# A change to a kernel

A Trainium2 kernel in raw Bass. Each change is traced through the code before it is run; then its result is given, and at the end why.

## The inputs

From the reference program:

~~~python
kernel_name = 'mk_seq_preln_d1_jaxref_r8_4159b4'
~~~

The reference program's inputs, by name, type and shape:

~~~text
L0_attn_x: float32 [8, 256, 256]
L0_attn_log_decay: float32 [16]
L0_attn_Wq: float32 [256, 256]
L0_attn_Wk: float32 [256, 256]
L0_attn_Wv: float32 [256, 256]
L0_attn_Wo: float32 [256, 256]
L0_attn_Wg1: float32 [256, 16]
L0_attn_Wg2: float32 [16, 256]
L0_attn_norm_w: float32 [256]
L0_ffn_router_w: float32 [256, 8]
L0_ffn_gate_w: float32 [8, 256, 512]
L0_ffn_up_w: float32 [8, 256, 512]
L0_ffn_down_w: float32 [8, 512, 256]
~~~

## The kernel

This version passes the check below. Parts that the changes do not touch are left out, as marked.

~~~python
from contextlib import ExitStack
import concourse.bass as bass
from concourse import mybir
ALU = mybir.AluOpType
ACT = mybir.ActivationFunctionType
AX = mybir.AxisListType
F32 = mybir.dt.float32
BF16 = mybir.dt.bfloat16
I32 = mybir.dt.int32
U32 = mybir.dt.uint32
P = 128
EPS = 1e-5
class Tile:
    def __init__(self, pair, half):
        self.pair, self.half = pair, half
    def index(self):
        return self.pair * 2 + self.half
    def later(self, n):
        return Tile(self.pair + (self.half + n) // 2, (self.half + n) % 2)
    def known(self):
        return isinstance(self.pair, int)
def lightning_block(nc, x, log_decay, wq, wk, wv, wo, wg1, wg2, norm_w, router_w, gate_w, up_w, down_w, out):
    B, N, D = x.shape
    H = log_decay.shape[0]
    HD = D // H
    E, _, F = gate_w.shape
    T = B * N // P
    KC = D // P
    FC = F // P
    HPC = P // HD
    SLOTS = T + E - 1
    ROOM = B * N + P
    ROWS = E * ROOM + P
    GU = 2 * KC * F
    EW = GU + FC * D
    REST = D + 2
    ROW = D + REST
    SKIP = 1 << 20
    assert N == 2 * P and D == 2 * P and F == 512 and H * HD == D and HD == 16
    x_rows = x.rearrange("b n d -> (b n) d")
    out_rows = out.rearrange("b n d -> (b n) d")
    sorted_rows = nc.dram_tensor("sorted_rows", (ROWS, ROW), F32, kind="Internal").ap()
    with ExitStack() as ctx:
        def sb(name, shape, dt=F32):
            return ctx.enter_context(nc.sbuf_tensor(name, shape, dt))
        def ps(name):
            return ctx.enter_context(nc.psum_tensor(name, [P, 512], F32))
        sems = {}
        def sem(name):
            if name not in sems:
                sems[name] = ctx.enter_context(nc.semaphore(name))
            return sems[name]
        w_exp = sb("w_exp", [P, E * EW])
        w_qkvg = sb("w_qkvg", [P, KC, 4 * D])
        w_o = sb("w_o", [P, KC, D])
        w_g1T = sb("w_g1T", [HD, D])
        w_g2 = sb("w_g2", [HD, D])
        w_r = sb("w_r", [P, KC, E])
        nw = sb("nw", [P, KC])
# ... lines 60 to 62 left out
        same_head = sb("same_head", [P, P])
        neg_half = sb("neg_half", [P, H])
        parity = sb("parity", [P, 2])
        ld_row = sb("ld_row", [P, H])
        ld_exp = sb("ld_exp", [P, D])
        ld_col = sb("ld_col", [P, KC])
        dist = sb("dist", [P, P])
        ahead = sb("ahead", [P, P])
        behind = sb("behind", [P, 1])
        decay = sb("decay", [P, H, P])
        k_decay = sb("k_decay", [P, D])
        q_decay = sb("q_decay", [P, KC, P])
        desc = sb("desc", [P, E])
        base = sb("base", [P, E])
        pad_row = sb("pad_row", [P, ROW])
        xin = [sb(f"xin{i}", [P, D]) for i in range(2)]
        xn = [sb(f"xn{i}", [P, D]) for i in range(2)]
# ... lines 80 to 84 left out
        qk = [sb(f"qk{i}", [P, 2 * D]) for i in range(2)]
        vx = [sb(f"vx{i}", [P, H // 2, 2, 2 * HD]) for i in range(2)]
        tg = [sb(f"tg{i}", [P, D]) for i in range(2)]
        qkT = [sb(f"qkT{i}", [P, 2 * KC, P]) for i in range(2)]
        q_blocks = [sb(f"q_blocks{i}", [P, KC, HPC, P]) for i in range(2)]
        kd = sb("kd", [P, D])
        qd = sb("qd", [P, KC, P])
# ... lines 92 to 148 left out
        tok_u = [sb(f"tok_u{i}", [P, 1], U32) for i in range(2)]
        xsT = [sb(f"xsT{i}", [P, KC, P]) for i in range(2)]
        hT = [probs[:, FC * i:FC * (i + 1), :] for i in range(2)]
        sg = [probs[:, FC * (i + 2):FC * (i + 3), :].rearrange("p c t -> p (c t)") for i in range(2)]
        hh = [q_blocks[i][:, 0, 0:FC, :].rearrange("p c t -> p (c t)") for i in range(2)]
        yo = [sb(f"yo{i}", [P, D]) for i in range(2)]
        PJ0, PJ1, TR, XT, SC0, SC1, OT, M = [ps(n) for n in ("PJ0", "PJ1", "TR", "XT", "SC0", "SC1", "OT", "M")]
        SC = [SC0, SC1]
        def v_heads(buf, c):
            pairs = HPC // 2
            flat = buf[:, c * pairs:(c + 1) * pairs, :, :].rearrange("p j a b -> p j (a b)")
            both = flat.rearrange("p j (a b) -> p j b a", a=4)[:, :, :, 0:4:3]
            return both.rearrange("p j b a -> p j a b")
        block = ctx.enter_context(nc.Block())
        def ready(eng, name, tile, per=1, extra=0):
            eng.wait_ge(sem(name), tile.index() * per + per + extra)
        def settle(eng):
            eng.sem_inc(sem("waited"), 1)
        def landed(eng, name, tile, n=1):
            eng.wait_ge(sem(f"{name}{tile.half}"), tile.pair * 16 * n + 16 * n)
        def freed(eng, name, tile, back=2, per=1, at=None):
            n = (tile.index() - back) * per + (per if at is None else at)
            if isinstance(n, int) and n <= 0:
                return
            eng.wait_ge(sem(name), n)
        def run_steps(eng, step, lo, hi):
            n = lo
            while n < hi:
                if n == 4:
                    with eng.Fori(2, (T - 2) // 2) as pair:
                        for half in range(2):
                            step(Tile(pair, half), None)
                    n = T - 2
                else:
                    step(Tile(n // 2, n % 2), n)
                    n += 1
        def valid(tile, n, shift):
            return n is None or 0 <= n + shift < T
        def pipeline(eng, parts):
            def step(tile, n):
                for part, shift in parts:
                    if valid(tile, n, shift):
                        part(tile.later(shift))
            run_steps(eng, step, -2, T + 2)
        def expert_pipeline(eng, parts):
            def step(s, n):
                for part, shift in parts:
                    if n is None or 0 <= n + shift < SLOTS:
                        part(s.later(shift))
            for n in range(-1, 4):
                step(Tile(n // 2, n % 2), n)
            with eng.Fori(2, (SLOTS - 1) // 2) as pair:
                step(Tile(pair, 0), None)
                step(Tile(pair, 1), None)
            for n in (SLOTS - 1, SLOTS):
                step(Tile(n // 2, n % 2), n)
        @block.sync
        def _(sp):
            for i, w in enumerate((wq, wk)):
                sp.dma_start(w_qkvg[:, :, i * D:(i + 1) * D], w.rearrange("(c p) e -> p c e", p=P)).then_inc(sem("w_qk_in"), 16)
            def load_x(t):
                freed(sp, "ln1", t)
                sp.dma_start(xin[t.half][:, :], x_rows[bass.ds(t.index() * P, P), :]).then_inc(sem(f"x_in{t.half}"), 16)
            def load_residual(t):
                if not (t.known() and t.index() < 2):
                    sp.wait_ge(sem(f"sorted{t.half}"), t.pair * 16)
                sp.dma_start(pay[t.half][:, D:2 * D], x_rows[bass.ds(t.index() * P, P), :]).then_inc(sem(f"res_in{t.half}"), 16)
            def load_expert(t):
                e = bass.ds(t.pair, 1)
                if t.half == 0:
                    for i, w in enumerate((gate_w, up_w)):
                        sp.dma_start(w_exp[:, bass.ds(t.pair * EW + i * KC * F, KC * F)].rearrange("p (c f) -> p c f", c=KC),
                                     w[e, :, :].rearrange("a (c p) f -> p (a c) f", p=P)).then_inc(sem("w_exp"), 16)
                else:
                    sp.dma_start(w_exp[:, bass.ds(t.pair * EW + GU, FC * D)].rearrange("p (c d) -> p c d", c=FC),
                                 down_w[e, :, :].rearrange("a (c p) d -> p (a c) d", p=P)).then_inc(sem("w_exp"), 16)
            pipeline(sp, [(load_x, 2), (load_residual, -1), (load_expert, 0)])
            sp.wait_ge(sem("pad"), 2)
            sp.wait_ge(sem("fill_row"), 1)
            for e in range(E):
                r = nc.sync.value_load(fill_row[0:1, e:e + 1], min_val=0, max_val=E * ROOM - P)
                sp.dma_start(sorted_rows[bass.ds(r, P), :], pad_row[:, :]).then_inc(sem("filled"), 16)
            sp.wait_ge(sem("filled"), 16 * E)
            sp.wait_ge(sem("spare_filled"), 16)
            sp.wait_ge(sem("sorted0"), 16 * (T // 2))
            sp.wait_ge(sem("sorted1"), 16 * (T // 2))
            sp.wait_ge(sem("slot_row"), 1)
            def row_of(s):
                return nc.sync.value_load(slot_row[0:1, bass.ds(s.index(), 1)], min_val=0, max_val=E * ROOM)
            def load_xs(s):
                r = row_of(s)
                freed(sp, "xsT_ps", s)
                sp.dma_start(xs[s.half][:, :], sorted_rows[bass.ds(r, P), 0:D]).then_inc(sem(f"xs_in{s.half}"), 16)
            def load_rest(s):
                r = row_of(s)
                freed(sp, "yo", s)
                sp.dma_start(rest[s.half][:, :], sorted_rows[bass.ds(r, P), D:ROW]).then_inc(sem(f"rest_in{s.half}"), 16)
            expert_pipeline(sp, [(load_xs, 1), (load_rest, -1)])
        @block.gpsimd
        def _(pool):
            pool.dma_start(ld_row[:, :], log_decay.rearrange("(a h) -> a h", a=1).broadcast_to([P, H])).then_inc(sem("ld_in"), 16)
            nc.gpsimd.memset(ident[:], 0.0).then_inc(sem("zeroed"), 1)
            pool.wait_ge(sem("zeroed"), 1)
            nc.gpsimd.affine_select(out=ident[:], in_=ident[:], compare_op=ALU.not_equal, fill=1.0, base=0,
                                    pattern=[[-1, P]], channel_multiplier=1).then_inc(sem("ident"), 1)
            for i in range(2):
                nc.gpsimd.memset(q_blocks[i][:], 0.0).then_inc(sem("q_zeroed"), 1)
                nc.gpsimd.memset(vx[i][:], 0.0).then_inc(sem("v_zeroed"), 1)
            nc.gpsimd.iota(dist[:], pattern=[[1, P]], base=0, channel_multiplier=-1,
                           allow_small_or_imprecise_dtypes=True).then_inc(sem("dist"), 1)
            nc.gpsimd.iota(ahead[:], pattern=[[1, P]], base=1, channel_multiplier=0,
                           allow_small_or_imprecise_dtypes=True).then_inc(sem("dist"), 1)
            nc.gpsimd.iota(behind[:], pattern=[[0, 1]], base=P - 1, channel_multiplier=-1,
                           allow_small_or_imprecise_dtypes=True).then_inc(sem("dist"), 1)
            pool.wait_ge(sem("dist"), 1)
            nc.gpsimd.tensor_scalar(dist[:], dist[:], 0.0, None, ALU.max).then_inc(sem("dist"), 1)
            nc.gpsimd.memset(same_head[:], 1.0).then_inc(sem("sh"), 1)
            blocks = same_head[:].rearrange("p (h d) -> p h d", d=HD)
            pool.wait_ge(sem("sh"), 1)
            nc.gpsimd.affine_select(out=blocks, in_=blocks, compare_op=ALU.is_ge, fill=0.0, base=0,
                                    pattern=[[-HD, HPC], [0, HD]], channel_multiplier=1).then_inc(sem("sh"), 1)
            pool.wait_ge(sem("sh"), 2)
            nc.gpsimd.affine_select(out=blocks, in_=blocks, compare_op=ALU.is_ge, fill=0.0, base=HD - 1,
                                    pattern=[[HD, HPC], [0, HD]], channel_multiplier=-1).then_inc(sem("sh"), 1)
            nc.gpsimd.memset(neg_half[:], -0.5).then_inc(sem("neg_half"), 1)
            nc.gpsimd.memset(ones_bf[:], 1.0).then_inc(sem("ones"), 1)
            pool.wait_ge(sem("ones"), 1)
            nc.gpsimd.affine_select(out=upper[:], in_=ones_bf[:], compare_op=ALU.is_gt, fill=0.0, base=0,
                                    pattern=[[1, P]], channel_multiplier=-1).then_inc(sem("ones"), 1)
            nc.gpsimd.memset(seen[:], 0.0).then_inc(sem("ones"), 1)
            nc.gpsimd.iota(desc[:], pattern=[[-1, E]], base=E, channel_multiplier=0,
                           allow_small_or_imprecise_dtypes=True).then_inc(sem("ones"), 1)
            nc.gpsimd.iota(base[:], pattern=[[ROOM, E]], base=0, channel_multiplier=0,
                           allow_small_or_imprecise_dtypes=True).then_inc(sem("ones"), 1)
            nc.gpsimd.iota(tok[:], pattern=[[0, 1]], base=0, channel_multiplier=1).then_inc(sem("tok"), 1)
            nc.gpsimd.iota(steps[:], pattern=[[0, E], [P, T]], base=0, channel_multiplier=0,
                           allow_small_or_imprecise_dtypes=True).then_inc(sem("consts"), 1)
            nc.gpsimd.memset(zero_row[:], 0.0).then_inc(sem("consts"), 1)
            nc.gpsimd.iota(slot_no[:], pattern=[[1, SLOTS], [0, E]], base=0, channel_multiplier=0,
                           allow_small_or_imprecise_dtypes=True).then_inc(sem("consts"), 1)
            nc.gpsimd.iota(woff_e[:], pattern=[[EW, E]], base=0, channel_multiplier=0,
                           allow_small_or_imprecise_dtypes=True).then_inc(sem("consts"), 1)
            nc.gpsimd.memset(pad_row[:, 0:ROW - 1], 0.0).then_inc(sem("pad"), 1)
            nc.gpsimd.memset(pad_row[:, ROW - 1:ROW].bitcast(I32), SKIP).then_inc(sem("pad"), 1)
            pool.wait_ge(sem("decay_exp"), H)
            nc.gpsimd.affine_select(out=decay[:], in_=decay[:], compare_op=ALU.is_ge, fill=0.0, base=0,
                                    pattern=[[0, H], [1, P]], channel_multiplier=-1).then_inc(sem("decay"), 1)
            pool.wait_ge(sem("pad"), 2)
            pool.dma_start(sorted_rows[E * ROOM:ROWS, :], pad_row[:, :]).then_inc(sem("spare_filled"), 16)
            def decays(t):
                if t.half == 0:
                    ready(pool, "qk_silu", t)
                    pool.wait_ge(sem("k_decay"), 1)
                    if not (t.known() and t.index() == 0):
                        pool.wait_ge(sem("state_ps"), t.pair)
                    nc.gpsimd.tensor_tensor(kd[:], qk[0][:, D:2 * D], k_decay[:], ALU.mult).then_inc(sem("kd"), 1)
                else:
                    ready(pool, "qkT", t)
                    pool.wait_ge(sem("q_decay"), KC)
                    if not (t.known() and t.index() == 1):
                        freed(pool, "pv", t, per=4)
                    nc.gpsimd.tensor_tensor(qd[:], qkT[1][:, 0:KC, :], q_decay[:], ALU.mult).then_inc(sem("qd"), 1)
            def inverse_root(t, dst, mid, src, scale, eps, name):
                nc.gpsimd.tensor_scalar(mid, src, scale, eps, ALU.mult, ALU.add).then_inc(sem(name + "_sum"), 1)
                ready(pool, name + "_sum", t)
                settle(pool)
                nc.gpsimd.tensor_tensor(dst, mid, neg_half[:, 0:dst.shape[1]], ALU.pow).then_inc(sem(name), 1)
            def ln1_root(t):
                ready(pool, "ln1_mv", t)
                freed(pool, "ln1", t)
                settle(pool)
                inverse_root(t, rs1[t.half][:], ve1[t.half][:], mv1[t.half][:, 1:2], 1.0, EPS, "ln1_rs")
            def ln2_root(t):
                ready(pool, "ln2_mv", t)
                freed(pool, "x2n", t)
                settle(pool)
                inverse_root(t, rs2[t.half][:], ve2[t.half][:], mv2[t.half][:, 1:2], 1.0, EPS, "ln2_rs")
            def sort(t):
                if t.known() and t.index() < 2:
                    pool.wait_ge(sem("tok"), 1)
                else:
                    pool.wait_ge(sem(f"sorted{t.half}"), t.pair * 16)
                    ready(pool, "tok", t)
                settle(pool)
                nc.gpsimd.tensor_copy(pay[t.half][:, ROW - 1:ROW].bitcast(I32), tok[:]).then_inc(sem("tok_in"), 1)
                ready(pool, "tok_in", t)
                settle(pool)
                nc.gpsimd.tensor_scalar(tok[:], tok[:], float(P), None, ALU.add).then_inc(sem("tok"), 1)
                ready(pool, "pos", t)
                settle(pool)
                pool.indirect_dma_start(out=sorted_rows, out_offset=bass.IndirectOffsetOnAxis(ap=pos[t.half][:, 0:1], axis=0),
                                        in_=pay[t.half][:, :], in_offset=None).then_inc(sem(f"sorted{t.half}"), 16)
            pool.wait_ge(sem("neg_half"), 1)
            pipeline(pool, [(ln1_root, 2), (decays, 1), (sort, -2), (ln2_root, -1)])
            def store(s):
                ready(pool, "yo", s)
                settle(pool)
                pool.indirect_dma_start(out=out_rows, out_offset=bass.IndirectOffsetOnAxis(ap=tok_u[s.half][:, 0:1], axis=0),
                                        in_=yo[s.half][:, :], in_offset=None, bounds_check=B * N - 1,
                                        oob_is_err=False).then_inc(sem(f"stored{s.half}"), 16)
            with pool.Fori(0, SLOTS // 2) as pair:
                store(Tile(pair, 0))
                store(Tile(pair, 1))
            store(Tile(SLOTS // 2, 0))
            pool.wait_ge(sem("stored0"), 16 * (SLOTS // 2 + 1))
            pool.wait_ge(sem("stored1"), 16 * (SLOTS // 2))
        @block.scalar
        def _(act):
            with nc.allow_non_contiguous_dma("4,096 numbers, once"):
                act.dma_start(w_g1T[:, :], wg1.rearrange("d k -> k d")).then_inc(sem("w_g12_in"), 16)
            act.dma_start(w_g2[:, :], wg2).then_inc(sem("w_g12_in"), 16)
            act.dma_start(w_qkvg[:, :, 2 * D:3 * D], wv.rearrange("(c p) e -> p c e", p=P)).then_inc(sem("w_v_in"), 16)
            act.dma_start(w_o[:, :, :], wo.rearrange("(c p) e -> p c e", p=P)).then_inc(sem("w_o_in"), 16)
            with nc.allow_non_contiguous_dma("256 numbers, once"):
                act.dma_start(nw[:, :], norm_w.rearrange("(c p) -> p c", p=P)).then_inc(sem("w_o_in"), 16)
            act.dma_start(w_r[:, :, :], router_w.rearrange("(c p) e -> p c e", p=P)).then_inc(sem("w_r_in"), 16)
            act.wait_ge(sem("ld_in"), 16)
            act.wait_ge(sem("dist"), 4)
            for h in range(H):
                nc.scalar.activation(decay[:, h, :], dist[:], ACT.Exp, scale=ld_row[:, h:h + 1]).then_inc(sem("decay_exp"), 1)
            nc.scalar.activation(ld_exp[:].rearrange("p (h d) -> p h d", d=HD),
                                 ld_row[:].rearrange("p (h a) -> p h a", a=1).broadcast_to([P, H, HD]), ACT.Copy).then_inc(sem("ld_exp"), 1)
            act.wait_ge(sem("ld_exp"), 1)
            nc.scalar.activation(k_decay[:], ld_exp[:], ACT.Exp, scale=behind[:, 0:1]).then_inc(sem("k_decay"), 1)
            act.wait_ge(sem("w_g_ps"), 1)
            nc.scalar.activation(w_qkvg[:, :, 3 * D:4 * D], M[:, :].rearrange("p (c e) -> p c e", c=KC), ACT.Copy).then_inc(sem("w_g"), 1)
            act.wait_ge(sem("ld_T"), KC)
            for c in range(KC):
                nc.scalar.activation(ld_col[:, c:c + 1], TR[:, c * P:c * P + 1], ACT.Copy).then_inc(sem("ld_col"), 1)
            act.wait_ge(sem("ld_col"), KC)
            for c in range(KC):
                nc.scalar.activation(q_decay[:, c, :], ahead[:], ACT.Exp, scale=ld_col[:, c:c + 1]).then_inc(sem("q_decay"), 1)
            def xT_out(t):
                ready(act, "xT_ps", t)
                freed(act, "vg_ps", t)
                nc.scalar.activation(xT[t.half][:].rearrange("p c t -> p (c t)"), XT[:, 0:D], ACT.Copy).then_inc(sem("xT"), 1)
            def oT_out(t):
                ready(act, "pv", t, 4)
                freed(act, "o_turned", t)
                nc.scalar.activation(oT[t.half][:].rearrange("p c t -> p (c t)"), OT[:, 0:D], ACT.Copy).then_inc(sem("oT"), 1)
            def onT_out(t):
                ready(act, "on_turned", t)
                freed(act, "attn_ps", t)
                nc.scalar.activation(onT[t.half][:].rearrange("p c t -> p (c t)"), XT[:, 0:D], ACT.Copy).then_inc(sem("onT"), 1)
            def qk_silu(t):
                ready(act, "qk_ps", t)
                freed(act, "qkT_ps", t)
                if t.half == 0:
                    if not (t.known() and t.index() == 0):
                        act.wait_ge(sem("kd"), t.pair)
                nc.scalar.activation(qk[t.half][:, :], PJ0[:, :], ACT.Silu).then_inc(sem("qk_silu"), 1)
            def v_silu(t):
                ready(act, "vg_ps", t)
                freed(act, "pv", t, per=4)
                if t.known() and t.index() < 2:
                    act.wait_ge(sem("v_zeroed"), 2)
                for c in range(KC):
                    nc.scalar.activation(v_heads(vx[t.half], c),
                                         PJ1[:, c * P:(c + 1) * P].rearrange("p (j a b) -> p j a b", a=2, b=HD),
                                         ACT.Silu).then_inc(sem("v"), 1)
                freed(act, "og", t)
                nc.scalar.activation(tg[t.half][:], PJ1[:, D:2 * D], ACT.Tanh,
                                     scale=0.5).then_inc(sem("tg"), 1)
            def qkT_out(t):
                ready(act, "qkT_ps", t)
                freed(act, "scored", t, per=4)
                if t.half == 1 and not (t.known() and t.index() == 1):
                    act.wait_ge(sem("qd"), t.pair)
                if t.known() and t.index() == 0:
                    act.wait_ge(sem("parity"), 2)
                if t.known() and t.index() < 2:
                    act.wait_ge(sem("q_zeroed"), 2)
                for j in range(HPC // 2):
                    r = slice(32 * j, 32 * j + 32)
                    for a in range(2):
                        nc.scalar.activation(q_blocks[t.half][r, :, 2 * j + a, :], TR[r, 0:D].rearrange("p (c t) -> p c t", c=KC),
                                             ACT.Copy, scale=parity[r, a:a + 1])
                lo = KC if t.half == 0 else 0
                nc.scalar.activation(qkT[t.half][:, lo:, :].rearrange("p c t -> p (c t)"), TR[:, lo * P:], ACT.Copy).then_inc(sem("qkT"), 1)
            def square(t):
                ready(act, "og", t)
                freed(act, "hsum", t)
                nc.scalar.activation(sq[t.half][:], og[t.half][:], ACT.Square).then_inc(sem("sq"), 1)
            def x2T_out(t):
                ready(act, "x2T_ps", t)
                freed(act, "logits_ps", t)
                nc.scalar.activation(x2T[t.half][:].rearrange("p c t -> p (c t)"), XT[:, D:2 * D], ACT.Copy).then_inc(sem("x2T"), 1)
            def logits_tanh(t):
                ready(act, "logits_ps", t)
                freed(act, "route", t)
                nc.scalar.activation(th[t.half][:], M[:, 0:E], ACT.Tanh, scale=0.5).then_inc(sem("th"), 1)
            pipeline(act, [(oT_out, -1), (xT_out, 1), (square, -1), (qk_silu, 1), (x2T_out, -2), (v_silu, 1),
                           (logits_tanh, -2), (qkT_out, 1), (onT_out, -1)])
            def xsT_out(s):
                ready(act, "xsT_ps", s)
                freed(act, "up_ps", s)
                nc.scalar.activation(xsT[s.half][:].rearrange("p c t -> p (c t)"), XT[:, 0:D], ACT.Copy).then_inc(sem("xsT"), 1)
            def h_silu(s):
                ready(act, "gate2_ps", s)
                freed(act, "hh", s)
                nc.scalar.activation(sg[s.half][:], SC0[:, :], ACT.Silu).then_inc(sem("sg"), 1)
            def hT_out(s):
                ready(act, "hT_ps", s)
                freed(act, "down_ps", s)
                nc.scalar.activation(hT[s.half][:].rearrange("p c t -> p (c t)"), TR[:, :], ACT.Copy).then_inc(sem("hT"), 1)
            expert_pipeline(act, [(hT_out, -1), (h_silu, 0), (xsT_out, 1)])
        @block.vector
        def _(dve):
            dve.wait_ge(sem("w_o_in"), 32)
            for c in range(KC):
                nc.vector.tensor_scalar(w_o[:, c, :], w_o[:, c, :], nw[:, c:c + 1], 3.0 / 8.0, ALU.mult, ALU.mult).then_inc(sem("w_o"), 1)
            def layer_norm(t, src, st, mv, name):
                nc.vector.bn_stats(st[t.half][:], src).then_inc(sem(name + "_st"), 1)
                ready(dve, name + "_st", t)
                settle(dve)
                nc.vector.bn_aggr(mv[t.half][:], st[t.half][:]).then_inc(sem(name + "_mv"), 1)
            def scale_rows(t, src, dst, mv, rs, name, done):
                ready(dve, name + "_rs", t)
                nc.vector.tensor_scalar(dst, src, mv[t.half][:, 0:1], rs[t.half][:, 0:1],
                                        ALU.subtract, ALU.mult).then_inc(sem(done), 1)
            def ln1(t):
                landed(dve, "x_in", t)
                freed(dve, "ln1_rs", t)
                layer_norm(t, xin[t.half][:], st1, mv1, "ln1")
            def ln1_rows(t):
                freed(dve, "xT_ps", t)
                scale_rows(t, xin[t.half][:], xn[t.half][:], mv1, rs1, "ln1", "ln1")
            def gate(t):
                ready(dve, "o_turned", t)
                ready(dve, "tg", t)
                freed(dve, "on", t)
                nc.vector.scalar_tensor_tensor(out=og[t.half][:], in0=tg[t.half][:], scalar=1.0,
                                               in1=M[:, 0:D], op0=ALU.add, op1=ALU.mult).then_inc(sem("og"), 1)
            def apply_decay(g):
                def part(t):
                    dve.wait_ge(sem("scored"), t.index() * 4 + g + 1)
                    freed(dve, "pv", t, back=1, per=4, at=g + 1)
                    if t.known() and t.index() == 0:
                        dve.wait_ge(sem("decay"), 1)
                    nc.vector.tensor_tensor(probs[:, 4 * g:4 * g + 4, :].rearrange("p h c -> p (h c)"), SC[g % 2][:, :],
                                            decay[:, 4 * g:4 * g + 4, :].rearrange("p h c -> p (h c)"), ALU.mult).then_inc(sem("probs"), 1)
                return part
            def state_out(t):
                if t.half == 0:
                    dve.wait_ge(sem("state_ps"), t.pair + 1)
                    if not (t.known() and t.index() == 0):
                        dve.wait_ge(sem("pv"), t.pair * 8)
                    nc.vector.tensor_tensor(state[:], OT[:, D:2 * D].rearrange("p (c e) -> p c e", c=KC),
                                            same_head[:].rearrange("p (a e) -> p a e", a=1).broadcast_to([P, KC, P]),
                                            ALU.mult).then_inc(sem("state"), 1)
            def head_sums(t):
                p = t.half
                ready(dve, "sq", t)
                freed(dve, "hroot", t)
                nc.vector.tensor_reduce(hsum[p][:], sq[p][:].rearrange("p (h d) -> p h d", d=HD), AX.X,
                                        ALU.add).then_inc(sem("hsum"), 1)
                ready(dve, "hsum", t)
                nc.vector.tensor_scalar(hmean[p][:], hsum[p][:], 1.0 / HD, 4 * EPS, ALU.mult, ALU.add).then_inc(sem("hmean"), 1)
                ready(dve, "hmean", t)
                nc.vector.tensor_scalar(hbits[p][:], hmean[p][:].bitcast(U32), 1, None, ALU.logical_shift_right).then_inc(sem("hbits"), 1)
                ready(dve, "hbits", t)
                nc.vector.tensor_scalar(hguess[p][:], hbits[p][:], -1.0, float(0x5F3759DF), ALU.mult, ALU.add).then_inc(sem("hguess"), 1)
            def square_root1(t):
                p = t.half
                ready(dve, "hguess", t)
                y = hguess[p][:].bitcast(F32)
                nc.vector.tensor_tensor(hsq[p][:], y, y, ALU.mult).then_inc(sem("hsq1"), 1)
            def times_mean1(t):
                p = t.half
                ready(dve, "hsq1", t)
                nc.vector.scalar_tensor_tensor(out=hstep[p][:], in0=hsq[p][:], scalar=-0.5, in1=hmean[p][:],
                                               op0=ALU.mult, op1=ALU.mult).then_inc(sem("hstep1"), 1)
            def root1(t):
                p = t.half
                ready(dve, "hstep1", t)
                nc.vector.scalar_tensor_tensor(out=hfirst[p][:], in0=hstep[p][:], scalar=1.5, in1=hguess[p][:].bitcast(F32),
                                               op0=ALU.add, op1=ALU.mult).then_inc(sem("hfirst"), 1)
            def square_root2(t):
                p = t.half
                ready(dve, "hfirst", t)
                nc.vector.tensor_tensor(hsq[p][:], hfirst[p][:], hfirst[p][:], ALU.mult).then_inc(sem("hsq2"), 1)
            def times_mean2(t):
                p = t.half
                ready(dve, "hsq2", t)
                nc.vector.tensor_tensor(hstep[p][:], hsq[p][:], hmean[p][:], ALU.mult).then_inc(sem("hstep2"), 1)
            def polynomial(t):
                p = t.half
                ready(dve, "hstep2", t)
                nc.vector.scalar_tensor_tensor(out=hpoly[p][:], in0=hstep[p][:], scalar=-10.0 / 3.0, in1=hstep[p][:],
                                               op0=ALU.add, op1=ALU.mult).then_inc(sem("hpoly"), 1)
            def root2(t):
                p = t.half
                ready(dve, "hpoly", t)
                freed(dve, "on", t)
                nc.vector.scalar_tensor_tensor(out=hroot[p][:], in0=hpoly[p][:], scalar=5.0, in1=hfirst[p][:],
                                               op0=ALU.add, op1=ALU.mult).then_inc(sem("hroot"), 1)
            def normalise(t):
                ready(dve, "hroot", t)
                freed(dve, "on_turned", t)
                nc.vector.tensor_tensor(on[t.half][:].rearrange("p (h d) -> p h d", d=HD),
                                        og[t.half][:].rearrange("p (h d) -> p h d", d=HD),
                                        hroot[t.half][:].rearrange("p (h a) -> p h a", a=1).broadcast_to([P, H, HD]),
                                        ALU.mult).then_inc(sem("on"), 1)
            def residual_ln2(t):
                ready(dve, "attn_ps", t)
                landed(dve, "res_in", t)
                res = pay[t.half][:, D:2 * D]
                nc.vector.tensor_tensor(res, res, M[:, D:2 * D], ALU.add).then_inc(sem("x1"), 1)
                ready(dve, "x1", t)
                freed(dve, "ln2_rs", t)
                layer_norm(t, res, st2, mv2, "ln2")
            def ln2_rows(t):
                scale_rows(t, pay[t.half][:, D:2 * D], pay[t.half][:, 0:D], mv2, rs2, "ln2", "x2n")
# ... lines 562 to 576 left out
            def place(t):
                p = t.half
                ready(dve, "rank_ps", t)
                nc.vector.tensor_tensor(rank[p][:], M[:, 16:16 + E], base[:], ALU.add).then_inc(sem("rank"), 1)
                nc.vector.tensor_tensor(seen[:], seen[:], mask[p][:], ALU.add).then_inc(sem("seen"), 1)
                ready(dve, "rank", t)
# ... lines 583 to 585 left out
                ready(dve, "posf", t)
                if not (t.known() and t.index() < 2):
                    dve.wait_ge(sem(f"sorted{p}"), t.pair * 16)
                nc.vector.tensor_copy(pos[p][:], posf[p][:]).then_inc(sem("pos"), 1)
            dve.wait_ge(sem("ones"), 5)
            dve.wait_ge(sem("sh"), 3)
            for a in range(2):
                nc.vector.tensor_reduce(parity[:, a:a + 1], same_head[:, HD * a:P:2 * HD], AX.X, ALU.add).then_inc(sem("parity"), 1)
            first_roots = [(square_root1, -1), (times_mean1, -1), (root1, -1)]
            roots = [(square_root2, -1), (times_mean2, -1), (polynomial, -1), (root2, -1)]
            pipeline(dve, [(ln1, 2), (ln2_rows, -2), (gate, -1), (ln1_rows, 2), (apply_decay(0), 0), (head_sums, -1),
                           *first_roots, (apply_decay(1), 0), (state_out, 0), *roots, (apply_decay(2), 0), (choose, -2), (normalise, -1),
                           (apply_decay(3), 0), (place, -2), (residual_ln2, -1)])
            links = [0]
            def link(ins):
                links[0] += 1
                ins.then_inc(sem("table_step"), 1)
                dve.wait_ge(sem("table_step"), links[0])
            dve.wait_ge(sem("counts_ps"), 1)
            dve.wait_ge(sem("consts"), 4)
            link(nc.vector.tensor_copy(cnt[:], M[0:1, 32:32 + E]))
            link(nc.vector.tensor_tensor(fill_f[:], cnt[:], base[0:1, :], ALU.add))
            nc.vector.tensor_copy(fill_row[:], fill_f[:]).then_inc(sem("fill_row"), 1)
            link(nc.vector.tensor_tensor(over[:], cnt[:].rearrange("p (e a) -> p e a", a=1).broadcast_to([1, E, T]), steps[:], ALU.is_gt))
            link(nc.vector.tensor_reduce(need[:], over[:], AX.X, ALU.add))
            link(nc.vector.tensor_tensor_scan(last[:], need[:], zero_row[:], 0.0, ALU.add, ALU.add))
            link(nc.vector.tensor_tensor(first[:], last[:], need[:], ALU.subtract))
            def over_slots(row):
                return row.rearrange("p (a e) -> p a e", a=1).broadcast_to([1, SLOTS, E])
            link(nc.vector.tensor_tensor(t_ge[:], slot_no[:], over_slots(first[:]), ALU.is_ge))
            link(nc.vector.tensor_tensor(t_in[:], slot_no[:], over_slots(last[:]), ALU.is_lt))
            link(nc.vector.tensor_tensor(t_own[:], t_ge[:], t_in[:], ALU.mult))
            link(nc.vector.tensor_tensor(t_row[:], slot_no[:], over_slots(first[:]), ALU.subtract))
            link(nc.vector.tensor_scalar(t_row2[:], t_row[:], float(P), float(-E * ROOM), ALU.mult, ALU.add))
            link(nc.vector.tensor_tensor(t_row[:], t_row2[:], over_slots(base[0:1, :]), ALU.add))
            link(nc.vector.tensor_tensor(t_val[:], t_row[:], t_own[:], ALU.mult))
            link(nc.vector.tensor_reduce(r_sum[:], t_val[:], AX.X, ALU.add))
            nc.vector.tensor_scalar(slot_row[:], r_sum[:], float(E * ROOM), None, ALU.add).then_inc(sem("slot_row"), 1)
            link(nc.vector.tensor_tensor(t_wt[:], t_own[:], over_slots(woff_e[:]), ALU.mult))
            link(nc.vector.tensor_reduce(w_sum[:], t_wt[:], AX.X, ALU.add))
            nc.vector.tensor_copy(slot_w[:], w_sum[:]).then_inc(sem("slot_w"), 1)
            def hidden(s):
                ready(dve, "up_ps", s)
                ready(dve, "sg", s)
                freed(dve, "hT_ps", s)
                nc.vector.tensor_tensor(hh[s.half][:], sg[s.half][:], SC1[:, :], ALU.mult).then_inc(sem("hh"), 1)
            def combine(s):
                ready(dve, "down_ps", s)
                landed(dve, "rest_in", s)
                if not (s.known() and s.index() < 2):
                    dve.wait_ge(sem(f"stored{s.half}"), s.pair * 16)
                nc.vector.tensor_copy(tok_u[s.half][:], rest[s.half][:, D + 1:D + 2].bitcast(U32)).then_inc(sem("tok_u"), 1)
                ready(dve, "tok_u", s)
                nc.vector.scalar_tensor_tensor(out=yo[s.half][:], in0=M[:, 0:D], scalar=rest[s.half][:, D:D + 1],
                                               in1=rest[s.half][:, 0:D], op0=ALU.mult, op1=ALU.add).then_inc(sem("yo"), 1)
            expert_pipeline(dve, [(hidden, 0), (combine, -1)])
        @block.tensor
        def _(pe):
            pe.wait_ge(sem("ident"), 1)
            pe.wait_ge(sem("ld_exp"), 1)
            for c in range(KC):
                nc.tensor.transpose(TR[:, c * P:(c + 1) * P], ld_exp[:, c * P:(c + 1) * P], ident[:]).then_inc(sem("ld_T"), 1)
            pe.wait_ge(sem("w_g12_in"), 32)
            for c in range(KC):
                ins = nc.tensor.matmul(M[:, c * D:(c + 1) * D], w_g1T[:, c * P:(c + 1) * P], w_g2[:, :], start=True, stop=True)
            ins.then_inc(sem("w_g_ps"), 1)
            def x_turn(t):
                ready(pe, "ln1", t)
                freed(pe, "onT", t, back=3)
                for c in range(KC):
                    ins = nc.tensor.transpose(XT[:, c * P:(c + 1) * P], xn[t.half][:, c * P:(c + 1) * P], ident[:])
                ins.then_inc(sem("xT_ps"), 1)
            def qk_proj(t):
                ready(pe, "xT", t)
                freed(pe, "qk_silu", t, back=1)
                if t.known() and t.index() == 0:
                    pe.wait_ge(sem("w_qk_in"), 32)
                for c in range(KC):
                    ins = nc.tensor.matmul(PJ0[:, :], xT[t.half][:, c, :], w_qkvg[:, c, 0:2 * D], start=(c == 0), stop=(c == KC - 1))
                ins.then_inc(sem("qk_ps"), 1)
            def vg_proj(t):
                freed(pe, "tg", t, back=1)
                if t.known() and t.index() == 0:
                    pe.wait_ge(sem("w_v_in"), 16)
                    pe.wait_ge(sem("w_g"), 1)
                for c in range(KC):
                    ins = nc.tensor.matmul(PJ1[:, :], xT[t.half][:, c, :], w_qkvg[:, c, 2 * D:4 * D], start=(c == 0), stop=(c == KC - 1))
                ins.then_inc(sem("vg_ps"), 1)
            def qk_turn(t):
                ready(pe, "qk_silu", t)
                freed(pe, "qkT", t, back=1)
                if t.known() and t.index() == 0:
                    pe.wait_ge(sem("ld_col"), KC)
                for c in range(2 * KC):
                    ins = nc.tensor.transpose(TR[:, c * P:(c + 1) * P], qk[t.half][:, c * P:(c + 1) * P], ident[:])
                ins.then_inc(sem("qkT_ps"), 1)
            def score(g):
                def part(t):
                    if g == 0:
                        ready(pe, "qkT", t)
                    freed(pe, "probs", t, back=1, per=4, at=g + 3)
                    c, h = g // 2, 4 * (g % 2)
                    nc.tensor.matmul(SC[g % 2][:, :], qkT[t.half][:, KC + c, :],
                                     q_blocks[t.half][:, c, h:h + 4, :].rearrange("p h c -> p (h c)"),
                                     start=True, stop=True).then_inc(sem("scored"), 1)
                return part
            def state_product(t):
                if t.half == 0:
                    pe.wait_ge(sem("kd"), t.pair + 1)
                    ready(pe, "v", t, KC)
                    freed(pe, "oT", t, back=1)
                    for c in range(KC):
                        ins = nc.tensor.matmul(OT[:, D + c * P:D + (c + 1) * P], kd[:, c * P:(c + 1) * P], v_heads(vx[0], c),
                                               start=True, stop=True)
                    ins.then_inc(sem("state_ps"), 1)
            def pv(g):
                def part(t):
                    c = g // 2
                    if g == 0:
# ... lines 705 to 707 left out
                        if t.half == 1:
                            pe.wait_ge(sem("qd"), t.pair + 1)
                    if t.half == 1 and g % 2 == 0:
                        nc.tensor.matmul(OT[:, c * P:(c + 1) * P], state[:, c, :], qd[:, c, :], start=True, stop=False,
                                         skip_group_check=True)
                    pe.wait_ge(sem("probs"), t.index() * 4 + g + 1)
                    for a in range(2):
                        for j in (2 * (g % 2), 2 * (g % 2) + 1):
                            head = c * HPC + 2 * j + a
                            ins = nc.tensor.matmul(OT[32 * j:32 * j + 32, c * P:(c + 1) * P], vx[t.half][:, c * HPC // 2 + j, a, :],
                                                   probs[:, head, :], start=(a == 0 and t.half == 0), stop=(a == 1),
                                                   skip_group_check=True)
                    ins.then_inc(sem("pv"), 1)
                return part
            def o_turn(t):
                ready(pe, "oT", t)
                freed(pe, "x1", t, back=1)
                for c in range(KC):
                    ins = nc.tensor.transpose(M[:, c * P:(c + 1) * P], oT[t.half][:, c, :], ident[:])
                ins.then_inc(sem("o_turned"), 1)
            def on_turn(t):
                ready(pe, "on", t)
                freed(pe, "x2T", t, back=1)
                ready(pe, "xT", t.later(2)) if not (t.known() and t.index() >= T - 2) else None
                for c in range(KC):
                    ins = nc.tensor.transpose(XT[:, c * P:(c + 1) * P], on[t.half][:, c * P:(c + 1) * P], ident[:])
                ins.then_inc(sem("on_turned"), 1)
            def attn_out(t):
                ready(pe, "onT", t)
                freed(pe, "rank", t, back=1)
                if t.known() and t.index() == 0:
                    pe.wait_ge(sem("w_o"), KC)
                for c in range(KC):
                    ins = nc.tensor.matmul(M[:, D:2 * D], onT[t.half][:, c, :], w_o[:, c, :], start=(c == 0), stop=(c == KC - 1))
                ins.then_inc(sem("attn_ps"), 1)
            def x2_turn(t):
                ready(pe, "x2n", t)
                if not (t.known() and t.index() >= T - 3):
                    ready(pe, "xT", t.later(3))
                else:
                    ready(pe, "onT", t)
                for c in range(KC):
                    ins = nc.tensor.transpose(XT[:, D + c * P:D + (c + 1) * P], pay[t.half][:, c * P:(c + 1) * P], ident[:])
                ins.then_inc(sem("x2T_ps"), 1)
            def logits(t):
                ready(pe, "x2T", t)
                if not (t.known() and t.index() == T - 1):
                    ready(pe, "og", t.later(1))
                if t.known() and t.index() == 0:
                    pe.wait_ge(sem("w_r_in"), 16)
                for c in range(KC):
                    ins = nc.tensor.matmul(M[:, 0:E], x2T[t.half][:, c, :], w_r[:, c, :], start=(c == 0), stop=(c == KC - 1))
                ins.then_inc(sem("logits_ps"), 1)
            def ranks(t):
                ready(pe, "mask", t)
                freed(pe, "seen", t, back=1)
                nc.tensor.matmul(M[:, 16:16 + E], upper[:], mask[t.half][:], start=True, stop=False)
                nc.tensor.matmul(M[:, 16:16 + E], ones_bf[:], seen[:], start=False, stop=True).then_inc(sem("rank_ps"), 1)
            pipeline(pe, [(x_turn, 1), (score(0), 0), (o_turn, -1), (qk_proj, 1), (score(1), 0), (state_product, 0),
                          (x2_turn, -2), (vg_proj, 1), (logits, -2), (qk_turn, 1), (score(2), 0), (pv(0), 0),
                          (score(3), 0), (ranks, -2), (pv(1), 0), (on_turn, -1), (pv(2), 0), (attn_out, -1), (pv(3), 0)])
# ... lines 769 to 773 left out
            def weights_of(s):
                settle(pe)
                return nc.tensor.value_load(slot_w[0:1, bass.ds(s.index(), 1)], min_val=0, max_val=(E - 1) * EW)
            def xs_turn(s):
                landed(pe, "xs_in", s)
                freed(pe, "xsT", s, back=1)
                for c in range(KC):
                    ins = nc.tensor.transpose(XT[:, c * P:(c + 1) * P], xs[s.half][:, c * P:(c + 1) * P], ident[:])
                ins.then_inc(sem("xsT_ps"), 1)
            def gate2(s):
                ready(pe, "xsT", s)
                freed(pe, "sg", s, back=1)
                w = weights_of(s)
                for c in range(KC):
                    ins = nc.tensor.matmul(SC0[:, :], xsT[s.half][:, c, :], w_exp[:, bass.ds(w + c * F, F)],
                                           start=(c == 0), stop=(c == KC - 1))
                ins.then_inc(sem("gate2_ps"), 1)
            def up2(s):
                freed(pe, "hh", s, back=1)
                w = weights_of(s)
                for c in range(KC):
                    ins = nc.tensor.matmul(SC1[:, :], xsT[s.half][:, c, :], w_exp[:, bass.ds(w + (KC + c) * F, F)],
                                           start=(c == 0), stop=(c == KC - 1))
                ins.then_inc(sem("up_ps"), 1)
            def h_turn(s):
                ready(pe, "hh", s)
                freed(pe, "hT", s, back=1)
                for c in range(FC):
                    ins = nc.tensor.transpose(TR[:, c * P:(c + 1) * P], hh[s.half][:, c * P:(c + 1) * P], ident[:])
                ins.then_inc(sem("hT_ps"), 1)
            def down(s):
                ready(pe, "hT", s)
                freed(pe, "yo", s, back=1)
                w = weights_of(s)
                for c in range(FC):
                    ins = nc.tensor.matmul(M[:, 0:D], hT[s.half][:, c, :], w_exp[:, bass.ds(w + GU + c * D, D)],
                                           start=(c == 0), stop=(c == FC - 1))
                ins.then_inc(sem("down_ps"), 1)
            expert_pipeline(pe, [(gate2, 0), (h_turn, -1), (up2, 0), (xs_turn, 1), (down, -1)])
_INS = ["L0_attn_x", "L0_attn_log_decay", "L0_attn_Wq", "L0_attn_Wk", "L0_attn_Wv", "L0_attn_Wo", "L0_attn_Wg1",
        "L0_attn_Wg2", "L0_attn_norm_w", "L0_ffn_router_w", "L0_ffn_gate_w", "L0_ffn_up_w", "L0_ffn_down_w"]
def kernel(**inputs):
# ... lines 816 to 820 left out
    for name in _INS:
        a = np.ascontiguousarray(inputs[name])
        arrays[f"in_{name}"] = a
        args.append(nc.dram_tensor(f"in_{name}", a.shape, mybir.dt.from_np(a.dtype), kind="ExternalInput").ap())
    out = nc.dram_tensor("out", inputs["L0_attn_x"].shape, F32, kind="ExternalOutput").ap()
    lightning_block(nc, *args, out)
    r = run_bass_kernel_spmd(nc, [arrays], core_ids=[0])
    return r.results[0]["out"]
~~~

## The check

Each version is built for the chip and then run in the instruction-level simulator with its race detector on. The run must end, and the outputs must be finite and agree with the reference within bounds. A version can fail by a data race, a semaphore race, a deadlock, NaN or inf, wrong values, a read of memory that it has not written, or a refusal by the build. The simulator fills memory that was never written with NaN and refuses most reads of bytes that still belong to an earlier tile.

## Change 1, to the kernel above

~~~diff
--- before.py
+++ after.py
@@ -251,9 +251,7 @@
             pool.wait_ge(sem("zeroed"), 1)
             nc.gpsimd.affine_select(out=ident[:], in_=ident[:], compare_op=ALU.not_equal, fill=1.0, base=0,
                                     pattern=[[-1, P]], channel_multiplier=1).then_inc(sem("ident"), 1)
-            for i in range(2):
-                nc.gpsimd.memset(q_blocks[i][:], 0.0).then_inc(sem("q_zeroed"), 1)
-                nc.gpsimd.memset(vx[i][:], 0.0).then_inc(sem("v_zeroed"), 1)
+            nc.gpsimd.memset(neg_half[:], -0.5).then_inc(sem("neg_half"), 1)
             nc.gpsimd.iota(dist[:], pattern=[[1, P]], base=0, channel_multiplier=-1,
                            allow_small_or_imprecise_dtypes=True).then_inc(sem("dist"), 1)
             nc.gpsimd.iota(ahead[:], pattern=[[1, P]], base=1, channel_multiplier=0,
@@ -262,6 +260,9 @@
                            allow_small_or_imprecise_dtypes=True).then_inc(sem("dist"), 1)
             pool.wait_ge(sem("dist"), 1)
             nc.gpsimd.tensor_scalar(dist[:], dist[:], 0.0, None, ALU.max).then_inc(sem("dist"), 1)
+            for i in range(2):
+                nc.gpsimd.memset(q_blocks[i][:], 0.0).then_inc(sem("q_zeroed"), 1)
+                nc.gpsimd.memset(vx[i][:], 0.0).then_inc(sem("v_zeroed"), 1)
             nc.gpsimd.memset(same_head[:], 1.0).then_inc(sem("sh"), 1)
             blocks = same_head[:].rearrange("p (h d) -> p h d", d=HD)
             pool.wait_ge(sem("sh"), 1)
@@ -270,7 +271,6 @@
             pool.wait_ge(sem("sh"), 2)
             nc.gpsimd.affine_select(out=blocks, in_=blocks, compare_op=ALU.is_ge, fill=0.0, base=HD - 1,
                                     pattern=[[HD, HPC], [0, HD]], channel_multiplier=-1).then_inc(sem("sh"), 1)
-            nc.gpsimd.memset(neg_half[:], -0.5).then_inc(sem("neg_half"), 1)
             nc.gpsimd.memset(ones_bf[:], 1.0).then_inc(sem("ones"), 1)
             pool.wait_ge(sem("ones"), 1)
             nc.gpsimd.affine_select(out=upper[:], in_=ones_bf[:], compare_op=ALU.is_gt, fill=0.0, base=0,
@@ -290,11 +290,6 @@
                            allow_small_or_imprecise_dtypes=True).then_inc(sem("consts"), 1)
             nc.gpsimd.memset(pad_row[:, 0:ROW - 1], 0.0).then_inc(sem("pad"), 1)
             nc.gpsimd.memset(pad_row[:, ROW - 1:ROW].bitcast(I32), SKIP).then_inc(sem("pad"), 1)
-            pool.wait_ge(sem("decay_exp"), H)
-            nc.gpsimd.affine_select(out=decay[:], in_=decay[:], compare_op=ALU.is_ge, fill=0.0, base=0,
-                                    pattern=[[0, H], [1, P]], channel_multiplier=-1).then_inc(sem("decay"), 1)
-            pool.wait_ge(sem("pad"), 2)
-            pool.dma_start(sorted_rows[E * ROOM:ROWS, :], pad_row[:, :]).then_inc(sem("spare_filled"), 16)
             def decays(t):
                 if t.half == 0:
                     ready(pool, "qk_silu", t)
@@ -338,8 +333,16 @@
                 settle(pool)
                 pool.indirect_dma_start(out=sorted_rows, out_offset=bass.IndirectOffsetOnAxis(ap=pos[t.half][:, 0:1], axis=0),
                                         in_=pay[t.half][:, :], in_offset=None).then_inc(sem(f"sorted{t.half}"), 16)
+            def more_constants(t):
+                if not (t.known() and t.index() == 0):
+                    return
+                pool.wait_ge(sem("decay_exp"), H)
+                nc.gpsimd.affine_select(out=decay[:], in_=decay[:], compare_op=ALU.is_ge, fill=0.0, base=0,
+                                        pattern=[[0, H], [1, P]], channel_multiplier=-1).then_inc(sem("decay"), 1)
+                pool.wait_ge(sem("pad"), 2)
+                pool.dma_start(sorted_rows[E * ROOM:ROWS, :], pad_row[:, :]).then_inc(sem("spare_filled"), 16)
             pool.wait_ge(sem("neg_half"), 1)
-            pipeline(pool, [(ln1_root, 2), (decays, 1), (sort, -2), (ln2_root, -1)])
+            pipeline(pool, [(ln1_root, 2), (more_constants, 2), (decays, 1), (sort, -2), (ln2_root, -1)])
             def store(s):
                 ready(pool, "yo", s)
                 settle(pool)
@@ -363,11 +366,11 @@
                 act.dma_start(nw[:, :], norm_w.rearrange("(c p) -> p c", p=P)).then_inc(sem("w_o_in"), 16)
             act.dma_start(w_r[:, :, :], router_w.rearrange("(c p) e -> p c e", p=P)).then_inc(sem("w_r_in"), 16)
             act.wait_ge(sem("ld_in"), 16)
+            nc.scalar.activation(ld_exp[:].rearrange("p (h d) -> p h d", d=HD),
+                                 ld_row[:].rearrange("p (h a) -> p h a", a=1).broadcast_to([P, H, HD]), ACT.Copy).then_inc(sem("ld_exp"), 1)
             act.wait_ge(sem("dist"), 4)
             for h in range(H):
                 nc.scalar.activation(decay[:, h, :], dist[:], ACT.Exp, scale=ld_row[:, h:h + 1]).then_inc(sem("decay_exp"), 1)
-            nc.scalar.activation(ld_exp[:].rearrange("p (h d) -> p h d", d=HD),
-                                 ld_row[:].rearrange("p (h a) -> p h a", a=1).broadcast_to([P, H, HD]), ACT.Copy).then_inc(sem("ld_exp"), 1)
             act.wait_ge(sem("ld_exp"), 1)
             nc.scalar.activation(k_decay[:], ld_exp[:], ACT.Exp, scale=behind[:, 0:1]).then_inc(sem("k_decay"), 1)
             act.wait_ge(sem("w_g_ps"), 1)
~~~

### Trace

1. The diff, hunk by hunk.
   - Pool setup: the `neg_half` memset moves ahead of the iotas (`neg_half` semaphore). The `q_blocks`/`vx` memsets move after the clamp of `dist` (`q_zeroed`, `v_zeroed`).
   - The old `neg_half` memset line goes.
   - The `decay_exp` wait, the `decay` select, the `pad` wait and the DMA to `sorted_rows[E * ROOM:ROWS, :]` leave the setup.
   - They return as `more_constants(t)`, for tile 0 only, in the Pool pipeline at shift 2 after `ln1_root`.
   - ScalarE: the `ld_exp` copy moves ahead of `act.wait_ge(sem("dist"), 4)` and the decay loop.

2. `neg_half`. Its reader is `inverse_root`, `neg_half[:, 0:dst.shape[1]]`. One memset remains with one increment, and `pool.wait_ge(sem("neg_half"), 1)` still stands before the pipeline. The write has therefore landed before the first `pow`. Its new neighbours write `ident` and `dist`, which are other buffers.

3. `dist`. Could the reordering let the clamp read early? The iotas raise `dist` to 1, 2, 3. The wait for 1 precedes the clamp, which raises it to 4. The wait between the iota of `dist` and the clamp is still there. The clamp keeps each value in its own partition, and no increment of `dist` was added or lost. ScalarE's wait for 4 needs all four, so `ahead` and `behind` are covered for `q_decay` and `k_decay`.

4. `q_blocks` and `vx`. Four memsets still give `q_zeroed` 2 and `v_zeroed` 2. First writers after them: `v_silu(0)` and `v_silu(1)` wait `v_zeroed` 2; `qkT_out(0)` and `qkT_out(1)` wait `q_zeroed` 2, before their activations. PE reads `q_blocks` in `score` only after `qkT`, and `vx` only after `v`. The later use of `q_blocks` as `hh` lies in the expert phase. The later memset position changes only timing. Does Pool wait on anything before these memsets that needs them? It waits only on its own `zeroed` and `dist`, so no cycle forms there.

5. Where `more_constants` runs. `run_steps` starts at n = -2 with `Tile(-1, 0)`. `later(2)` gives pair -1 + (0+2)//2 = 0, half 0: index 0, known. `valid` asks 0 <= -2+2, true. So it emits once, after `ln1_root(0)`. At n = -1 the tile is index 1 and it returns. At n = 2, 3 the indices are 4, 5. In the `Fori` the pair is not an int, so `known()` is False and it returns before calling `index()` in a comparison. The last trips, n = T-2 on, have n + 2 >= T and are invalid. Result: one `decay` increment and one `spare_filled` of 16, as before.

6. Deadlock through the delayed `decay`? Pool at n = -2 first runs `ln1_root(0)`, waiting `ln1_mv` 1. VectorE must first pass `w_o_in` 32, `ones` 5 and `sh` 3. `ones` comes from memset, select, `seen`, `desc`, `base`: five, all in the Pool setup ahead of the pipeline; `sh` is three, also ahead. Its parity reductions wait on nothing more.
   `ln1(0)` needs `x_in0`, which SP issues at its n = -2, where `freed` returns at once. So `ln1_mv` arrives. VectorE then waits in `ln1_rows(0)` for `ln1_rs` 1, which Pool gives inside `ln1_root(0)` before `more_constants`.
   Then Pool waits `decay_exp` 16. ScalarE reaches the loop after `ld_in` 16 and `dist` 4, both from Pool's setup, with nothing from the pipeline. It completes 16 activations. Pool continues.

7. VectorE's demand for `decay`. `apply_decay(0)` at tile 0 waits `decay` 1, at n = 0. Before it VectorE does n = -2 and n = -1: `ln1(1)`, `ln1_rows(1)`, and at n = 0 `ln1(2)`, `ln1_rows(2)`; of these four all but `ln1(1)` wait for `ln1_rs`. Pool at n = -1 runs `ln1_root(1)`, then `decays(0)`, which waits `qk_silu` 1 and `k_decay` 1. `qk_silu(0)` needs PE's `qk_proj(0)` from `xT`, from `ln1` 1: tile 0 data only. No link of that chain needs `decay`. Pool at n = 0 runs `ln1_root(2)`, whose `freed(pool, "ln1", t)` needs `ln1` 1. The select was issued at n = -2, before all of these. Closed.

8. Data order on `decay`. ScalarE writes 16 planes, each raising `decay_exp`. Pool waits 16, selects in place, raises `decay`. VectorE reads after `decay` 1 at tile 0; later `apply_decay` groups and tiles follow on the same engine with no rewriting of `decay` shown. Closed by the same two waits, Pool's merely placed later.

9. Did the removed waits protect something between their old and new places? The wait on `pad` 2 moved with its only Pool reader, the spare DMA. SP waits `pad` 2 itself for its fills. The wait on `decay_exp` 16 formerly put `ld_in` and `dist` behind Pool before the pipeline. Pool pipeline reads are `mv1`, `neg_half`, `qk`, `k_decay`, `qkT`, `q_decay`, `tok`, `pay`, `pos`. `ln1_root` waits `ln1_mv`; `decays` waits `qk_silu`, `k_decay`, and for odd tiles `qkT`, `q_decay`; `sort` waits `tok`, `pos`. Each has its own wait, so none borrowed the removed one.

10. The spare DMA against the scatter. It writes rows E*ROOM to ROWS. Row positions of tokens are base, e*ROOM, plus rank, with B*N tokens in all and ROOM = B*N + P, so valid positions stay under E*ROOM. (The step from rank to `posf` in `place` is partly left out; it is untouched.) SP's fills have starts at most E*ROOM - P, ending at E*ROOM. Readers of the spare rows, `load_xs`/`load_rest`, come after SP waits `spare_filled` 16. Disjoint writes and a waited read.

11. ScalarE hunk. `ld_exp` reads only `ld_row`, guarded by `ld_in` 16, still above it. `k_decay` is still after `act.wait_ge(sem("ld_exp"), 1)` and after `dist` 4 for `behind`. PE waits `ld_exp` 1 and `ident` 1 before transposing into TR, and may now do so during the decay loop; that loop touches SBUF only, so no PSUM bank is shared. PE's M matmuls need `w_g12_in`; ScalarE reads M only after `w_g_ps` 1, and TR only after `ld_T` KC. PE's next TR write, `qk_turn(0)`, waits `ld_col` KC. Next M writes come after longer chains: `o_turn(0)` needs `oT` from ScalarE, behind its M copy in program order, and through `vg_proj(0)`'s `w_g` wait on PE itself.

12. Weighing. The moved instructions keep their operands, engines and increment totals, so build legality is unaffected. The riskiest new place is the Pool stall on `decay_exp` 16 inside the pipeline; it is closed by ScalarE's loop needing only `ld_in` and `dist`, both set up earlier, and by `ln1_rs` being given first. The new access to `decay` is closed by `dve.wait_ge(sem("decay"), 1)`. No fault was found, so the forecast is a pass.

Verdict before the run: it passes the check (chance of passing: 95 in 100).

### Result

The version passed the check.

## Why change 1 passed

A near version deadlocked:

~~~text
DeadlockException: Deadlock detected!
simulate(): machine quiescent with 11 timeline(s) still parked — deadlock:
  The program has branches, so an instruction said to be still to come may never run.
  Core 0: DVE is stuck at I-1388 (TensorTensor, kernel.py:491): decay (Sem193) is 0 and must be >= 1. Nothing found on this core adds to it.
  Core 0: PL is stuck at I-611 (EventSemaphore, just before kernel.py:307): ln1_mv (Sem131) is 3 and must be >= 4. DVE I-1405 (BNStatsAggregate, kernel.py:467) would add 1, but comes 11 instructions after I-1388, where DVE is stuck; 4 more instructions would add to it.
[cut]
~~~

From that version to this one:

~~~diff
--- before.py
+++ after.py
@@ -337,9 +337,9 @@
                 if not (t.known() and t.index() == 0):
                     return
-                    pool.wait_ge(sem("decay_exp"), H)
-                    nc.gpsimd.affine_select(out=decay[:], in_=decay[:], compare_op=ALU.is_ge, fill=0.0, base=0,
-                                            pattern=[[0, H], [1, P]], channel_multiplier=-1).then_inc(sem("decay"), 1)
-                    pool.wait_ge(sem("pad"), 2)
-                    pool.dma_start(sorted_rows[E * ROOM:ROWS, :], pad_row[:, :]).then_inc(sem("spare_filled"), 16)
+                pool.wait_ge(sem("decay_exp"), H)
+                nc.gpsimd.affine_select(out=decay[:], in_=decay[:], compare_op=ALU.is_ge, fill=0.0, base=0,
+                                        pattern=[[0, H], [1, P]], channel_multiplier=-1).then_inc(sem("decay"), 1)
+                pool.wait_ge(sem("pad"), 2)
+                pool.dma_start(sorted_rows[E * ROOM:ROWS, :], pad_row[:, :]).then_inc(sem("spare_filled"), 16)
             pool.wait_ge(sem("neg_half"), 1)
             pipeline(pool, [(ln1_root, 2), (more_constants, 2), (decays, 1), (sort, -2), (ln2_root, -1)])
~~~

The most fragile place is the relocated `decay` select, whose single `.then_inc(sem("decay"), 1)` must be emitted once. In `more_constants` the early `return` sits under `if not (t.known() and t.index() == 0):`, and `pool.wait_ge(sem("decay_exp"), H)` with the select and the spare DMA stands outside that `if`. At n = -2 `Tile(-1, 0).later(2)` is tile 0, so the body is emitted once, after `ln1_root(0)`. `apply_decay(0)` at tile 0 then meets `dve.wait_ge(sem("decay"), 1)`.

In the near version those lines are indented after the `return`, inside the `if`, so no call emits them. The message agrees: "decay (Sem193) is 0 and must be >= 1. Nothing found on this core adds to it." VectorE parks before `ln1(3)`, having done three `bn_aggr`, so Pool waits with `ln1_mv` at 3 for 4, which is tile 3.

The stall on `decay_exp` closes no cycle: ScalarE's 16 exponentials need `ld_in` 16 and `dist` 4, both raised by earlier Pool instructions, and `ln1_rs` for tile 0 is issued first. The rule, from the code and the message, is that a wait needs an increment that is emitted and can be reached.

On a chip. No chip run of this version is shown, and a pass in the simulator leaves that open.

The trace in hindsight. The forecast was right. Step 5 decided it by emitting the body once, at n = -2; steps 6 and 7 ruled out a cycle through `ln1_rs` and `decay_exp`. Step 9 is false in "Pool pipeline reads are `mv1`, `neg_half`, `qk`, `k_decay`, `qkT`, `q_decay`, `tok`, `pay`, `pos`": `ln2_root` also reads `mv2`, and `inverse_root` reads back `ve1` and `ve2`. These have their own waits, `ln2_mv`, `ln1_rs_sum` and `ln2_rs_sum`, so its conclusion stands. Step 4's "`vx` only after `v`" rests, for odd tiles, on left-out lines in `pv`; step 10 rests partly on left-out lines of `place`. The pass settles both in the simulator.

To carry over. When one-time setup moves into a pipeline part guarded by an early return, check by indentation and by the trip numbers that its increment is emitted exactly once, and that the engine feeding its wait needs nothing later from the stalled queue.
